# A change to a kernel

A Trainium2 kernel in raw Bass. Each change is traced through the code before it is run; then its result is given, and at the end why.

## The inputs

From the reference program:

~~~python
kernel_name = 'mk_early_fusion_embed_d1_tok_img1024_r4_794f15'
~~~

The reference program's inputs, by name, type and shape:

~~~text
x: float32 [16, 3, 96, 96]
x_txt: int32 [16, 32]
L0_tok_W: float32 [256, 768]
L0_tok_b: float32 [256]
L0_txt_weight_l: float32 [32000, 128]
L0_txt_weight_r: float32 [128, 256]
L0_attn_W_q: float32 [256, 1024]
L0_attn_W_k: float32 [256, 1024]
L0_attn_W_v: float32 [256, 1024]
L0_attn_W_gate: float32 [256, 1024]
L0_attn_b_gate: float32 [1024]
L0_attn_W_o: float32 [1024, 256]
L0_ffn_Wg: float32 [256, 8]
L0_ffn_W1: float32 [8, 256, 512]
L0_ffn_b1: float32 [8, 512]
L0_ffn_W2: float32 [8, 512, 256]
L0_ffn_b2: float32 [8, 256]
~~~

## The kernel

This version passes the check below. Parts that the changes do not touch are left out, as marked.

~~~python
from contextlib import ExitStack
import numpy as np
import concourse.bass as bass
from concourse import mybir
F32 = mybir.dt.float32
F32R = mybir.dt.float32r
I32 = mybir.dt.int32
U32 = mybir.dt.uint32
ALU = mybir.AluOpType
ACT = mybir.ActivationFunctionType
AX_X = mybir.AxisListType.X
P = 128
B, NP, NT = 16, 36, 32
T = NP + NT
TOK = B * T
D, PD = 256, 768
# ... lines 17 to 19 left out
HP = H // 2
E, FH = 8, 512
DC, PC, FC = D // P, PD // P, FH // P
HALF = TOK // 2
GB = 4
G = B // GB
# ... lines 26 to 40 left out
    end, at, parts = GT * (g + 1), 0, []
# ... lines 42 to 51 left out
RT = -(-TOK // P)
DUP = RT * P - TOK
PICKS = 2
# ... lines 55 to 67 stand in the diff
        cursor = [16512]
        def sb(name, shape, dt=F32, at=None):
            c = cursor if at is None else at
            t = nc.alloc_sbuf_tensor_at(name, shape, dt, offset=c[0])
            c[0] += -(-int(np.prod(shape[1:])) * 4 // 32) * 32
            assert c[0] <= nc.sbuf_usable_end
            return t
        hT = sb("hT", [P, DC, TOK])
        at_xn = cursor[0]
        xnhi = sb("xnhi", [P, DC, TOK], F32R)
# ... lines 78 to 84 stand in the diff
        ident = sb("ident", [P, P])
        mean_w = sb("mean_w", [P, P])
# ... lines 87 to 90 left out
        u_ok = sb("u_ok", [P, B])
        ok_col = sb("ok_col", [P, 1])
# ... lines 93 to 98 stand in the diff
        steps = sb("steps", [P, E, BN])
        block_start = sb("block_start", [P, NB])
        block_no = sb("block_no", [P, NB, E])
        place = sb("place", [P, P])
        row_no = sb("row_no", [P, RT, PICKS])
        ones_e = sb("ones_e", [P, E])
        spare_no = sb("spare_no", [P, NB])
        top = sb("top", [P, RT, E])
        topi = sb("topi", [P, RT, E], U32)
        low = sb("low", [P, RT, E])
# ... lines 109 to 112 left out
        before = sb("before", [P, E])
# ... lines 114 to 148 left out
        over = [start_w]
# ... lines 150 to 152 left out
        assert PICKS * RT * D <= E * WF
        w2 = sb("w2", [P, E, WF], at=over)
        b2 = sb("b2", [P, E, D], at=over)
        hrow = sb("hrow", [P, RT, D], at=over)
        at_place = sb("at_place", [P, A, P], F32R, at=over)
# ... lines 158 to 165 stand in the diff
        rstd_r = sb("rstd_r", [P, RT], at=over)
# ... lines 167 to 181 stand in the diff
        token = sb("token", [P, NB], at=over)
        spare = sb("spare", [P, NB], at=over)
        gather_u = sb("gather_u", [P, NB], U32, at=over)
# ... lines 185 to 196 left out
        over = [start]
# ... lines 198 to 206 left out
        ps = ctx.enter_context(nc.psum_tensor("ps", [P, 8, 512], F32))
# ... lines 208 to 214 left out
        def squares(c):
            return oT[:, DC * c:DC * (c + 1), 0:HALF]
        def rstd(c):
# ... lines 218 to 223 stand in the diff
            return (token0(r) + P - 1) // GT
        s_idx_in, s_idx, s_gath = sem("s_idx_in"), sem("s_idx"), sem("s_gath")
        s_emb_in = [sem(f"s_emb_in{i}") for i in range(EP + 1)]
        s_wr, s_wo, s_wg = sem("s_wr"), sem("s_wo"), sem("s_wg")
        s_const = sem("s_const")
        s_gt_mm, s_gt = sem("s_gt_mm"), sem("s_gt")
        s_patch_mm, s_text_mm, s_emb, s_txt = sem("s_patch_mm"), sem("s_text_mm"), sem("s_emb"), sem("s_txt")
        s_mean, s_xc, s_sq, s_var, s_std = sem("s_mean"), sem("s_xc"), sem("s_sq"), sem("s_var"), sem("s_std")
        s_rstd, s_xn, s_xnhi, s_xnlo = sem("s_rstd"), sem("s_xn"), sem("s_xnhi"), sem("s_xnlo")
        s_wload = [sem("s_wload0"), sem("s_wload1")]
        s_whi, s_wlo = sem("s_whi"), sem("s_wlo")
        s_proj, s_exp, s_u, s_scan, s_ku = sem("s_proj"), sem("s_exp"), sem("s_u"), sem("s_scan"), sem("s_ku")
        s_uok, s_qraw, s_a, s_qa = sem("s_uok"), sem("s_qraw"), sem("s_a"), sem("s_qa")
        s_vmm, s_vev, s_pmm, s_p, s_omm, s_o = (sem(n) for n in ("s_vmm", "s_vev", "s_pmm", "s_p", "s_omm", "s_o"))
        s_wv, s_wvhi, s_wvlo = sem("s_wv"), sem("s_wvhi"), sem("s_wvlo")
# ... lines 239 to 246 stand in the diff
        s_prob, s_exps, s_share, s_place, s_entry, s_tabmm, s_owner, s_tab = (
            sem(n) for n in ("s_prob", "s_exps", "s_share", "s_place", "s_entry", "s_tabmm", "s_owner", "s_tab"))
        s_w1, s_w2, s_bias, s_w1hi, s_w1lo, s_xthi = (
            sem(n) for n in ("s_w1", "s_w2", "s_bias", "s_w1hi", "s_w1lo", "s_xthi"))
        s_gx = [sem(f"s_gx{i}") for i in range(XG)]
        s_tx, s_xt, s_up, s_hb, s_th, s_hr, s_dn, s_yb = (
            sem(n) for n in ("s_tx", "s_xt", "s_up", "s_hb", "s_th", "s_hr", "s_dn", "s_yb"))
        s_gw, s_gset, s_gproj, s_gread, s_gterm, s_gbc, s_gdone = (
            sem(n) for n in ("s_gw", "s_gset", "s_gproj", "s_gread", "s_gterm", "s_gbc", "s_gdone"))
        s_link, s_link2, s_first, s_causal = sem("s_link"), sem("s_link2"), sem("s_first"), sem("s_causal")
        block = ctx.enter_context(nc.Block())
        def early(n, count):
            return isinstance(n, int) and n < count
        def proj_done(hp, mat, c):
# ... lines 261 to 267 stand in the diff
                return FIRST
            return {} if hp // 2 + 1 >= IT else ODD if hp % 2 else EVEN
        @block.sync
        def _(sp):
            sp.dma_start(idx_i[:], x_idx).then_inc(s_idx_in, 16)
            for i in range(EP):
                k = slice(i * PC // EP, (i + 1) * PC // EP)
                sp.dma_start(wtok[:, k], w_tok[:, k]).then_inc(s_emb_in[i], 16)
                sp.dma_start(pt[:, 0, k], patches[0, :, k]).then_inc(s_emb_in[i], 16)
# ... lines 277 to 289 stand in the diff
                sp.dma_start(wv[:], w_v[k]).then_inc(s_wv, 16)
            load_value_weights(1)
            for hp in range(1, HP):
                if hp + 1 < HP:
                    sp.wait_ge(s_wlo, hp)
                    sp.dma_start(wraw[(hp + 1) % 2][:], w_attn[hp + 1, :, 0:WA + 1]).then_inc(s_wload[(hp + 1) % 2], 16)
# ... lines 296 to 298 left out
                for e in (hp - 1,) if hp < HP - 1 else (hp - 1, hp):
                    sp.dma_start(w1[:, e], w_1[:, e]).then_inc(s_w1, 16)
            sp.wait_ge(s_ok, 1)
            in_range = sp.value_load(ok_sum[0:1, 0:1], min_val=0, max_val=P)
            with sp.If(in_range < P):
                with sp.Fori(0, HP) as hp:
                    sp.wait_ge(s_gdone, hp + 1)
                    sp.dma_start(gw[:], w_attn[bass.ds(hp, 1)].rearrange("o p n -> (o p) n")
                                 ).then_inc(s_gw, 16)
            sp.wait_ge(s_way, 1)
            sp.wait_ge(s_o, 4 * HP)
            sp.dma_start(w2[:], w_2).then_inc(s_w2, 16)
            sp.dma_start(b2[:], b_2.to_broadcast([P, E * D])).then_inc(s_bias, 16)
            for r in range(RT):
                sp.wait_ge(s_norm, r + 1)
                p0 = DUP if r == RT - 1 else 0
                for i in range(PICKS):
                    at = i * TOK + token0(r)
                    sp.dma_start(xrows[at + p0:at + P], xrow[p0:P, r]).then_inc(s_xrows, 16)
            sp.wait_ge(s_xrows, 16 * PICKS * RT)
            for i in range(NY):
                sp.wait_ge(s_scat[i], 16 * len(range(i, NB, NY)))
# ... lines 321 to 342 left out
        def _(pe):
# ... lines 344 to 353 left out
            def embed_text(c):
                if c == 0:
                    pe.wait_ge(s_const, 5)
                    pe.wait_ge(s_gath, 16 * G)
# ... lines 358 to 366 left out
            def mean(c):
                pe.wait_ge(s_emb, c + 1)
                pe.wait_ge(s_txt, c + 1)
# ... lines 370 to 374 left out
            def variance(c):
                pe.wait_ge(s_sq, c + 1)
                for j in range(2):
                    for m in range(DC):
# ... lines 379 to 384 stand in the diff
            def project(hp, par, mat, c):
                k = proj_slot(hp, mat, c)
# ... lines 387 to 389 left out
                three(pe, [ps[:, 2 * k + j, 0:GT] for j in range(2)], pairs).then_inc(s_proj, 1)
            def first_projections():
# ... lines 392 to 397 stand in the diff
                pe.wait_ge(s_wvlo, 1)
                first_values(0)
# ... lines 400 to 409 left out
            def value_tiles(j, bank):
                for q in range(2 if j < VC - 1 else 1):
                    r = 2 * j + q
                    w = P if r < VT - 1 else VTAIL
                    tok = slice(r * P, r * P + w)
# ... lines 415 to 435 left out
            def mix(a, par, g, bank=7):
                pe.wait_ge(s_p, 4 * a + g + 1)
                pe.wait_ge(s_vev, VC * (a // 2) + g + 2)
                if early(a, HP) and a == HP - 1 and g:
                    pe.wait_ge(s_o, 4 * a + g - 1)
                elif not (early(a, 1) and g == 0):
                    pe.wait_ge(s_o, 4 * a + g)
                new = GT * g
                for r, t0, t1, at in PARTS[g]:
                    for lo, hi in ((t0, min(new, t1)), (max(new, t0), t1)):
                        for h in range(2 if lo < hi else 0):
                            last = pe.matmul(ps[DK * h:DK * (h + 1), bank, lo - GT * g:hi - GT * g],
                                             vt[(a // 2) % 2][:, r, par * P + DK * h:par * P + DK * (h + 1)],
                                             pb[g % 2][:, h, at + lo - t0:at + hi - t0],
                                             start=r == 2 * g, stop=r == 2 * g + 2)
                    new = max(new, t1)
                last.then_inc(s_omm, 1)
            def pair_step(hp):
# ... lines 454 to 458 left out
                if early(hp, 2):
                    pe.wait_ge(s_exp, 2)
# ... lines 461 to 472 stand in the diff
                chunk(1)
                pe.wait_ge(s_exp, 2 * hp + 2)
                project(hp, par, KEY, 1)
                mix(hp - 1, 1 - par, 0)
# ... lines 477 to 490 left out
            embed_patches(1)
            embed_text(0)
# ... lines 493 to 502 stand in the diff
            mix(HP - 2, 0, G - 1)
            pe.wait_ge(s_okcol, 1)
            pe.wait_ge(s_vev, VC * IT)
# ... lines 506 to 521 stand in the diff
            pair_scores(HP - 1, 1, 0)
            out_part(1, 0, HP - 1)
            mix(HP - 1, 1, 0, bank=6)
            pair_scores(HP - 1, 1, 1)
            out_part(2, 0, 4)
# ... lines 527 to 534 left out
            def general():
                with pe.Fori(0, HP) as hp:
# ... lines 537 to 548 left out
                    with pe.Fori(0, T) as d:
                        pe.wait_ge(s_gterm, T * hp + d + 1)
# ... lines 551 to 555 left out
            pe.wait_ge(s_ok, 1)
            in_range = pe.value_load(ok_sum[0:1, 0:1], min_val=0, max_val=P)
# ... lines 558 to 654 stand in the diff
                    buf, count = b % XG, 16 * (b // XG + 1)
                pe.wait_ge(s_gx[buf], count)
                if not early(b, 2):
# ... lines 658 to 684 left out
            def down(b, par):
# ... lines 686 to 689 left out
                for j in range(FC):
                    last = pe.matmul(ps[:, 5 + par, 0:D], hr[par][:, j * P:(j + 1) * P],
                                     w2[:, bass.ds(e, 1), j * D:(j + 1) * D].rearrange("p o n -> p (o n)"),
                                     start=(j == 0), stop=(j == FC - 1))
                last.then_inc(s_dn, 1)
            def block_step(b, par, buf=None, count=None):
                up(b + 1, 1 - par)
# ... lines 697 to 710 stand in the diff
            pe.wait_ge(s_hrow, RT)
            turn_x(0, 0)
# ... lines 713 to 730 left out
        def _(act):
# ... lines 732 to 742 left out
            def deviation(c):
                act.wait_ge(s_var, c + 1)
                act.activation(banks(deviation_at(c)), slot(2 * c), ACT.Sqrt, bias=eps[:]).then_inc(s_std, 1)
# ... lines 746 to 750 left out
            def split_pair(hp, par, wload):
# ... lines 752 to 755 left out
                act.activation(bneg[par][:], wraw[par][:, WA:WA + 1], ACT.Copy, scale=-1.0).then_inc(s_whi, 1)
            def split_values(k):
# ... lines 758 to 760 left out
                act.activation(wvhi[:], wv[:], ACT.Copy).then_inc(s_wvhi, 1)
            def evacuate_gate(hp, par, c):
                tok = slice(c * HALF, (c + 1) * HALF)
                act.wait_ge(s_whi, hp + 1)
                act.wait_ge(s_proj, proj_done(hp, GATE, c))
                if not early(hp, 1):
                    act.wait_ge(s_scan, 2 * hp - 1 + c)
                later = u_g[:, tok].rearrange("p (b t) -> p b t", t=T)[:, :, 1:T]
                act.activation(u_g[:, tok].rearrange("p (j b t) -> p j b t", j=2, t=T)[:, :, :, 1:T],
                               slot(proj_slot(hp, GATE, c)).rearrange("p j (b t) -> p j b t", t=T)[:, :, :, 1:T],
                               ACT.Exp, bias=bneg[par][:], scale=-1.0).then_inc(s_exp, 1)
                act.wait_ge(s_exp, 2 * hp + 1 + c)
                act.activation(later, later, ACT.Copy, bias=1.0).then_inc(s_u, 1)
            def evacuate_q(hp, c):
# ... lines 775 to 777 left out
                act.activation(half(qraw, c), slot(proj_slot(hp, QUERY, c)), ACT.Copy).then_inc(s_qraw, 1)
            def evacuate_values(k, j, bank=6):
# ... lines 780 to 783 left out
                else:
                    act.activation(vt[k % 2][0:VTAIL, 2 * j], ps[0:VTAIL, bank, 0:VW], ACT.Copy).then_inc(s_vev, 1)
            def evacuate_o(a, g, bank=7):
                act.wait_ge(s_omm, 4 * a + g + 1)
                act.activation(oT[:, a, g * GT:(g + 1) * GT], ps[:, bank, 0:GT], ACT.Copy
                               ).then_inc(s_o, 1)
            def pair_step(hp):
                par, chunks = hp % 2, value_chunks(hp)
                def chunk(at):
# ... lines 793 to 801 stand in the diff
                evacuate_o(hp - 1, 0)
# ... lines 803 to 810 left out
            def split_expert(e):
                act.activation(w1hi[:, e], w1[:, e], ACT.Copy).then_inc(s_w1hi, 1)
            act.wait_ge(s_const, 4)
# ... lines 814 to 851 left out
            def general():
                with act.Fori(0, HP) as hp:
                    act.wait_ge(s_gw, 16 * hp + 16)
                    act.wait_ge(s_gdone, hp + 1)
                    act.activation(gneg[:], gw[:, WA:WA + 1], ACT.Copy, scale=-1.0).then_inc(s_gset, 1)
# ... lines 857 to 865 left out
            def relu(b, par):
# ... lines 867 to 871 left out
                for j in range(FC):
                    col = b1[:, bass.ds(e, 1), j:j + 1].rearrange("p o n -> p (o n)")
                    last = act.activation(hr[par][:, j * P:(j + 1) * P], ps[:, 3 + par, j * P:(j + 1) * P], ACT.Relu,
                                          bias=col)
                last.then_inc(s_hr, 1)
            load_table(ACT.Sqrt)
            def deviation_of(r):
                act.wait_ge(s_mom, r + 1)
# ... lines 880 to 924 stand in the diff
            act.wait_ge(s_owner, 1)
# ... lines 926 to 934 left out
        def _(dve):
            links = [0]
            def link(ins):
                links[0] += 1
                ins.then_inc(s_link, 1)
                dve.wait_ge(s_link, links[0])
# ... lines 941 to 948 left out
            def embed_text(c):
# ... lines 950 to 954 left out
                last.then_inc(s_txt, 1)
            def centre(c):
                dve.wait_ge(s_mean, c + 1)
                dve.wait_ge(s_emb, c + 1)
                dve.wait_ge(s_txt, c + 1)
# ... lines 960 to 965 stand in the diff
                dve.wait_ge(s_rstd, c + 1)
                dve.wait_ge(s_sq, c + 1)
                for m in range(DC):
                    last = dve.tensor_tensor(xc[:, c, m, :], xc[:, c, m, :], rstd(c), ALU.mult)
                last.then_inc(s_xn, 1)
            def split_stream(c):
                dve.wait_ge(s_xnhi, c + 1)
                tok = slice(c * HALF, (c + 1) * HALF)
                dve.tensor_tensor(xnlo[:, :, tok], xc[:, c], xnhi[:, :, tok].bitcast(F32), ALU.subtract
                                  ).then_inc(s_xnlo, 1)
            def scan(hp, c):
# ... lines 977 to 979 left out
                dve.tensor_tensor_scan(U[:, c * HALF:(c + 1) * HALF], u_g[:, c * HALF:(c + 1) * HALF], first[:],
                                       1.0, ALU.mult, ALU.add).then_inc(s_scan, 1)
            def decay_keys(hp, par, c):
# ... lines 983 to 986 left out
                dve.tensor_tensor(half(kU[par][:, 0:TOK], c), slot(proj_slot(hp, KEY, c)), half(U, c), ALU.mult).then_inc(s_ku, 1)
            def in_bounds(hp):
                dve.wait_ge(s_uok, hp + 1)
                dve.scalar_tensor_tensor(u_ok[:], U[:].rearrange("p (b t) -> p b t", t=T)[:, :, T - 1], U_LIMIT,
                                         u_ok[:], ALU.is_le, ALU.mult).then_inc(s_uok, 1)
# ... lines 992 to 995 left out
            def mask(a, g, bank=4):
# ... lines 997 to 1000 left out
                dve.tensor_tensor(pb[g % 2][:, :, 0:PW[g]].bitcast(U32), ps[:, bank:bank + 2, 0:PW[g]].bitcast(U32), keep,
                                  ALU.bitwise_and).then_inc(s_p, 1)
# ... lines 1003 to 1016 left out
            embed_text(0)
# ... lines 1018 to 1024 stand in the diff
            for i in range(2):
                dve.memset(kU[i][:, TOK:VT * P], 0.0)
                dve.memset(vt[i][VTAIL:P, VT - 1], 0.0)
            dve.wait_ge(s_const, 6)
            dve.tensor_scalar(causal[:].bitcast(I32), causal[:], -1.0, None, ALU.mult)
# ... lines 1030 to 1045 left out
            def general():
# ... lines 1047 to 1056 left out
                with dve.Fori(0, HP) as hp:
# ... lines 1058 to 1067 left out
                    with dve.Fori(0, T, 2) as d:
                        for i in range(2):
                            dve.tensor_tensor(gprod[:], gq[:], gk[i][:], ALU.mult).then_inc(s_gterm, 1)
# ... lines 1071 to 1075 left out
                            dve.wait_ge(s_gbc, T * hp + d + i + 1)
# ... lines 1077 to 1081 left out
                    dve.tensor_copy(oT[:, bass.ds(hp, 1), :], gsum[:].unsqueeze(1))
                    dve.drain().then_inc(s_gdone, 1)
            in_range = dve.value_load(ok_sum[0:1, 0:1], min_val=0, max_val=P)
            with dve.If(in_range < P):
                general()
# ... lines 1087 to 1093 stand in the diff
                link(dve.reciprocal(rstd_r[:, r:r + 1], std[:, r:r + 1]))
                dve.wait_ge(s_mom, r + 1)
# ... lines 1096 to 1108 stand in the diff
                dve.wait_ge(s_count, r + n)
                dve.wait_ge(s_pick, r + n)
                dve.tensor_tensor(rank_e[:, 0:PICKS * n], rank[:, a],
                                  pick[:, r:r + n].bitcast(F32).rearrange("p r i e -> p (r i) e"), ALU.mult
# ... lines 1113 to 1158 stand in the diff
            link(dve.tensor_reduce(blocks[:, 1:1 + E], more[:], AX_X, ALU.add))
            link(dve.tensor_tensor_scan(before[:], ones_e[:], blocks[:, 0:E], 0.0, ALU.mult, ALU.add))
            find_places(RT - 1, 1)
# ... lines 1162 to 1168 stand in the diff
                dve.tensor_tensor(in_block[:, a], block_start[:].unsqueeze(1).to_broadcast([P, RT, NB]),
                                  border[:, a].unsqueeze(2).to_broadcast([P, RT, NB]), ALU.is_equal).then_inc(s_entry, 1)
            link(dve.tensor_tensor(passed[:], before[:].unsqueeze(1).to_broadcast([P, NB, E]), block_no[:], ALU.is_le))
# ... lines 1172 to 1183 stand in the diff
                link(dve.reciprocal(rs[:, 0, :], rs[:, 0, :]))
                link(dve.tensor_tensor(pr[:], pr[:], rs[:, 0, :].unsqueeze(2).to_broadcast([P, RT, E]), ALU.mult))
                link(dve.tensor_tensor(rs[:, 1, :], pr[:, :, 0], pr[:, :, 1], ALU.add))
                link(dve.reciprocal(rs[:, 1, :], rs[:, 1, :]))
# ... lines 1188 to 1190 left out
            def copy_x(b, par):
# ... lines 1192 to 1194 left out
                dve.tensor_copy(xthi[par][:], ps[:, 7 * par, 0:D]).then_inc(s_xthi, 1)
# ... lines 1196 to 1245 left out
        def _(pool):
# ... lines 1247 to 1302 left out
            def scale_q(hp, par):
                for c in range(2):
# ... lines 1305 to 1308 left out
                    tok = slice(c * HALF, (c + 1) * HALF)
# ... lines 1310 to 1331 left out
            def gather(b):
                if b >= XG:
                    pool.wait_ge(s_tx, b - XG + 1)
                pool.indirect_dma_start(out=xg[b % XG][:], out_offset=None, in_=xrows,
                                        in_offset=bass.IndirectOffsetOnAxis(ap=gather_u[:, b:b + 1], axis=0),
                                        bounds_check=PICKS * TOK - 1).then_inc(s_gx[b % XG], 16)
# ... lines 1338 to 1343 left out
            pool.wait_ge(s_tab, 1)
            pool.wait_ge(s_xrows, 16 * PICKS * RT)
            for b in range(XG + 2):
                gather(b)
            pool.wait_ge(s_tab, 2)
# ... lines 1349 to 1352 left out
def kernel(x, x_txt, L0_tok_W, L0_tok_b, L0_txt_weight_l, L0_txt_weight_r, L0_attn_W_q, L0_attn_W_k, L0_attn_W_v,
# ... lines 1354 to 1359 left out
    def rows(w, n):
        w = a(w)
        return w.reshape(n, P, w.shape[-1]).transpose(1, 0, 2)
# ... lines 1363 to 1365 left out
    arrays = {
        "x_idx": c(a(x_txt).reshape(G, P).T),
        "patches": c(runs.transpose(0, 3, 2, 1)),
        "w_tok": c(rows(a(L0_tok_W).T, PC)),
        "b_tok": c(a(L0_tok_b).reshape(DC, P).T),
        "w_l": c(a(L0_txt_weight_l)),
        "w_r": c(a(L0_txt_weight_r)),
# ... lines 1373 to 1378 stand in the diff
        "b_1": c(a(L0_ffn_b1).reshape(E, FC, P).transpose(2, 0, 1)),
        "b_2": a(L0_ffn_b2).reshape(1, E * D),
    }
    nc = bacc.Bacc("TRN2", target_bir_lowering=False, num_devices=1)
    ins = {n: nc.dram_tensor(n, v.shape, mybir.dt.from_np(v.dtype), kind="ExternalInput").ap()
           for n, v in arrays.items()}
    out = nc.dram_tensor("out", (TOK, D), F32, kind="ExternalOutput").ap()
    xrows = nc.dram_tensor("xrows", (PICKS * TOK, D), F32, kind="Internal").ap()
    yrows = nc.dram_tensor("yrows", (PICKS * TOK + NB * P, D), F32, kind="Internal").ap()
# ... lines 1388 to 1390 left out
~~~

## The check

Each version is built for the chip and then run in the instruction-level simulator with its race detector on. The run must end, and the outputs must be finite and agree with the reference within bounds. A version can fail by a data race, a semaphore race, a deadlock, NaN or inf, wrong values, a read of memory that it has not written, or a refusal by the build. The simulator fills memory that was never written with NaN and refuses most reads of bytes that still belong to an earlier tile. The race detector takes semaphore waits and drains, with what follows from them, as order. Queue order serves between TensorE's matmuls and transposes, except in the row-tile case below; on another engine it does not order a compute instruction's write after an earlier compute instruction's read, whatever the distance. It also counts as data races, when nothing orders them, two engines on one PSUM bank and 32-partition quadrant, reads included; two matmuls from different row tiles of one tiling mode into one bank and quadrant; and two Pool instructions in which different Q7 cores both read or both write the same 16 partitions, the cores being counted from each operand's start partition. A wait on an engine's compute instruction covers its earlier compute instructions. Most reads of SBUF or PSUM bytes last written under another tensor's name are refused, padding included.

## Change 1, to the kernel above

~~~diff
--- before.py
+++ after.py
@@ -55,13 +55,15 @@
 A = PICKS * RT
 NB = (PICKS * TOK - E) // P + E
 BN = -(-TOK // P)
-OPB = (0, 1, 2, 3, 5)
+OPB = (0, 1, 2, 3, 5, 4)
+OW = D + E
+LG = slice(P, P + E)
 XG = 3
 NY = 4
 COMB = ((0, 3), (3, 6), (6, 8), (8, 9))
 UNROLL = 2 * XG
 assert (NB - 6) % UNROLL == 0
-def build(nc, x_idx, patches, w_tok, b_tok, w_l, w_r, w_attn, w_v, w_o, w_gate, w_1, w_2, b_1, b_2, out, xrows, yrows):
+def build(nc, x_idx, patches, w_tok, b_tok, w_l, w_r, w_attn, w_v, w_o, w_ot, w_gate, w_1, w_2, b_1, b_2, out, xrows, yrows):
     with ExitStack() as ctx:
         def sem(name):
             return ctx.enter_context(nc.semaphore(name))
@@ -78,7 +80,7 @@
         xnlo = sb("xnlo", [P, DC, TOK], F32R)
         start_o = cursor[0]
         oT = sb("oT", [P, HP, TOK])
-        wo = sb("wo", [P, HP, D])
+        wo = sb("wo", [P, HP, OW])
         end_o = cursor[0]
         causal = sb("causal", [P, sum(PW)])
         first = sb("first", [P, HALF])
@@ -93,6 +95,7 @@
         ok_sum = sb("ok_sum", [1, 1], I32)
         b1 = sb("b1", [P, E, FC])
         wg = sb("wg", [P, DC, E])
+        own = sb("own", [P, DC, P + E])
         tri = sb("tri", [P, P], F32R)
         ones_m = sb("ones_m", [P, P], F32R)
         expert_no = sb("expert_no", [P, RT, PICKS, E])
@@ -158,8 +161,9 @@
         assert over[0] <= start_hi
         over = [at_xn]
         xrow = sb("xrow", [P, RT, D], at=over)
-        xT = [sb(f"xT{i}", [P, D], at=over) for i in range(2)]
         pick = sb("pick", [P, RT, PICKS, E], F32R, at=over)
+        prev = sb("prev", [P, RT, E], F32R, at=over)
+        pair_e = sb("pair_e", [P, E], at=over)
         spread = [sb(f"spread{i}", [P, 6], at=over) for i in range(2)]
         moments = sb("moments", [P, RT, 2], at=over)
         std = sb("std", [P, RT], at=over)
@@ -167,15 +171,13 @@
         shift = sb("shift", [P, RT], at=over)
         rank_e = sb("rank_e", [P, 2 * PICKS, E], at=over)
         rank_f = sb("rank_f", [P, A], at=over)
-        rank_i = sb("rank_i", [P, A], I32, at=over)
-        place_i = sb("place_i", [P, A], I32, at=over)
         place_of = sb("place_of", [P, A], at=over)
+        high = sb("high", [P, A], at=over)
         assert over[0] <= start_o
         over = [start_o]
         more = sb("more", [P, E, BN], at=over)
         base_e = sb("base_e", [P, A, E], at=over)
         base = sb("base", [P, A], at=over)
-        high = sb("high", [P, A], at=over)
         border = sb("border", [P, A], at=over)
         in_block = sb("in_block", [P, A, NB], F32R, at=over)
         table = sb("table", [P, NB], at=over)
@@ -218,6 +220,11 @@
             return oT[:, 2 * DC + c, 0:HALF]
         def deviation_at(c):
             return oT[:, 2 * DC + 2 + c, 0:HALF]
+        wot = oT[:, 0:4, HALF:HALF + 512]
+        def summed(r):
+            return ps[:, OPB[r % len(OPB)], 0:2 * (P + E)].rearrange("p (c n) -> p c n", n=P + E)[:, :, 0:P]
+        def gated(r):
+            return ps[:, OPB[r % len(OPB)], LG]
         def token0(r):
             return min(r * P, TOK - P)
         def last_group(r):
@@ -239,8 +246,8 @@
         s_okcol, s_okmm, s_ok, s_way = sem("s_okcol"), sem("s_okmm"), sem("s_ok"), sem("s_way")
         s_op, s_mom, s_std2, s_shift, s_norm, s_hrow = (
             sem(n) for n in ("s_op", "s_mom", "s_std2", "s_shift", "s_norm", "s_hrow"))
-        s_turn, s_xT, s_lgmm, s_pick, s_count, s_ranked = (
-            sem(n) for n in ("s_turn", "s_xT", "s_lgmm", "s_pick", "s_count", "s_ranked"))
+        s_pick, s_prev, s_count, s_ranked = (sem(n) for n in ("s_pick", "s_prev", "s_count", "s_ranked"))
+        s_wot, s_gmean, s_own, s_wogmm, s_wog = (sem(n) for n in ("s_wot", "s_gmean", "s_own", "s_wogmm", "s_wog"))
         s_xrows, s_out = sem("s_xrows"), sem("s_out")
         s_yin, s_comb = [sem(f"s_yin{i}") for i in range(len(COMB))], sem("s_comb")
         s_scat = [sem(f"s_scat{i}") for i in range(NY)]
@@ -261,7 +268,7 @@
             return MATS * c + mat + 1 if early(hp, 1) else 2 * MATS * hp + 2 * mat + c + 1
         def proj_slot(hp, mat, c):
             return {GATE: 0, KEY: 1, QUERY: 3}[mat] if early(hp, 1) else c
-        EVEN, ODD = {2: 0, 4: 1, 5: 2}, {3: 3, 5: 4}
+        EVEN, ODD = {3: 0, 4: 1, 5: 2}, {3: 3, 5: 4}
         FIRST = {1: 0, 2: 1, 3: 2, 4: 3, 5: 4}
         def value_chunks(hp):
             if hp == 1:
@@ -277,13 +284,16 @@
                 if i == 0:
                     sp.dma_start(wr[:], w_r).then_inc(s_wr, 16)
                     sp.dma_start(btok[:], b_tok).then_inc(s_wr, 16)
+                    sp.dma_start(wg[:], w_gate).then_inc(s_wg, 16)
             sp.dma_start(pt[:, 1], patches[1]).then_inc(s_emb_in[EP], 16)
             for hp in range(2):
                 sp.dma_start(wraw[hp][:], w_attn[hp, :, 0:WA + 1]).then_inc(s_wload[hp], 16)
                 if hp == 0:
                     sp.dma_start(wv[:], w_v[0]).then_inc(s_wv, 16)
-            sp.dma_start(wo[:], w_o).then_inc(s_wo, 16)
-            sp.dma_start(wg[:], w_gate).then_inc(s_wg, 16)
+            sp.dma_start(wot, w_ot).then_inc(s_wot, 16)
+            for m in range(DC):
+                o = m * (P + E)
+                sp.dma_start(wo[:, :, o:o + P], w_o[:, :, m * P:(m + 1) * P]).then_inc(s_wo, 16)
             sp.dma_start(b1[:], b_1).then_inc(s_bias, 16)
             def load_value_weights(k):
                 sp.wait_ge(s_wvlo, k)
@@ -379,6 +389,20 @@
                         last = pe.matmul(ps[:, 4 * c + j, 0:GT], mean_w[:], banks(squares(c)[:, m, :])[:, j, :],
                                          start=(m == 0), stop=(m == DC - 1))
                 last.then_inc(s_var, 1)
+            def gate_means():
+                pe.wait_ge(s_wg, 16)
+                pe.wait_ge(s_txt, 1)
+                for m in range(DC):
+                    last = pe.matmul(ps[:, 2, 0:E], mean_w[:], wg[:, m, :], start=(m == 0), stop=(m == DC - 1))
+                last.then_inc(s_gmean, 1)
+            def gate_of_heads():
+                pe.wait_ge(s_own, 1)
+                pe.wait_ge(s_wot, 16)
+                for a in range(HP):
+                    for m in range(DC):
+                        last = pe.matmul(ps[:, 2, (1 + a) * E:(2 + a) * E], wot[:, 2 * m + a // 4, a % 4 * P:(a % 4 + 1) * P],
+                                         own[:, m, P * (1 - m):P * (1 - m) + E], start=(m == 0), stop=(m == DC - 1))
+                last.then_inc(s_wogmm, 1)
             def keep_warm(n, bank):
                 for _ in range(n):
                     pe.matmul(ps[:, bank, :], mean_w[:], first[:, 0:512], start=True, stop=True)
@@ -392,6 +416,7 @@
                 pe.wait_ge(s_wlo, 1)
                 pe.wait_ge(s_xnlo, 1)
                 project(0, 0, GATE, 0)
+                pe.wait_ge(s_wog, 1)
                 project(0, 0, KEY, 0)
                 project(0, 0, QUERY, 0)
                 pe.wait_ge(s_std, 2)
@@ -461,12 +486,12 @@
                     pe.wait_ge(s_ku, 2)
                 pe.wait_ge(s_qraw, 2 * hp - 1)
                 project(hp, par, GATE, 0)
-                if not early(hp, 2):
-                    mix(hp - 2, par, G - 1)
                 pe.wait_ge(s_qraw, 2 * hp)
                 project(hp, par, GATE, 1)
                 if early(hp, 2):
                     pe.wait_ge(s_vev, VC)
+                else:
+                    mix(hp - 2, par, G - 1)
                 pair_scores(hp - 1, 1 - par, 0)
                 pe.wait_ge(s_exp, 2 * hp + 1)
                 project(hp, par, KEY, 0)
@@ -493,10 +518,12 @@
             embed_text(1)
             mean(0)
             mean(1)
+            gate_means()
             pe.wait_ge(s_const, 6)
             variance(0)
             variance(1)
-            keep_warm(7, 7)
+            keep_warm(3, 7)
+            gate_of_heads()
             first_projections()
             for hp in range(1, HP):
                 pair_step(hp)
@@ -506,16 +533,15 @@
             pe.matmul(ps[0:1, 6, 0:1], ok_col[:, 0:1], ones[:, 0:1], start=True, stop=True).then_inc(s_okmm, 1)
             def out_part(r, a0, a1):
                 tok, bank = slice(token0(r), token0(r) + P), OPB[r % len(OPB)]
-                if a0 == 0:
-                    if r >= len(OPB):
-                        pe.wait_ge(s_hrow, r - len(OPB) + 1)
-                    for m in range(DC):
-                        pe.matmul(ps[:, bank, m * P:(m + 1) * P], hT[:, m, tok], ident[:], start=(m == 0), stop=False)
+                if a0 == 0 and r >= len(OPB):
+                    pe.wait_ge(s_hrow, r - len(OPB) + 1)
                 for a in range(a0, a1):
-                    last = pe.matmul(ps[:, bank, 0:D], oT[:, a, tok], wo[:, a, :], start=False, stop=(a == HP - 1))
+                    last = pe.matmul(ps[:, bank, 0:OW], oT[:, a, tok], wo[:, a, :], start=(a == 0), stop=(a == HP - 1))
+                    for m in range(DC if a == 0 else 0):
+                        pe.matmul(ps[:, bank, m * P:m * P + P + E], hT[:, m, tok], own[:, m, :], start=False, stop=False)
                 if a1 == HP:
                     last.then_inc(s_op, 1)
-            pe.wait_ge(s_wo, 16)
+            pe.wait_ge(s_wo, 16 * DC)
             pe.wait_ge(s_qraw, 2 * HP)
             pe.wait_ge(s_o, 4 * (HP - 2) + 2)
             out_part(0, 0, HP - 1)
@@ -558,97 +584,51 @@
             with pe.If(in_range < P):
                 for r in range(4):
                     tok = slice(token0(r), token0(r) + P)
-                    pe.matmul(ps[:, OPB[r], 0:D], oT[:, 0, tok], wo[:, 0, :], start=False, stop=True)
+                    pe.matmul(ps[:, OPB[r], 0:OW], oT[:, 0, tok], wo[:, 0, :], start=False, stop=True)
                 general()
                 pe.wait_ge(s_way, 1)
                 for r in range(4):
                     out_part(r, 0, HP - 1)
-            def turn(r):
-                pe.wait_ge(s_norm, r + 1)
-                if r >= 1:
-                    pe.wait_ge(s_xT, r)
-                for m in range(DC):
-                    o = m * P
-                    last = pe.transpose(ps[:, 4, o:o + P], xrow[:, r, m * P:(m + 1) * P], ident[:])
-                last.then_inc(s_turn, 1)
-            def logits(r):
-                pe.wait_ge(s_xT, r + 1)
-                if r >= 1:
-                    pe.wait_ge(s_pick, r)
-                for m in range(DC):
-                    last = pe.matmul(ps[:, 6, r * E:(r + 1) * E], xT[r % 2][:, m * P:(m + 1) * P], wg[:, m, :],
-                                     start=(m == 0), stop=(m == DC - 1))
-                last.then_inc(s_lgmm, 1)
             def count(r):
                 pe.wait_ge(s_pick, r + 1)
+                if r >= 1:
+                    pe.wait_ge(s_prev, r)
                 if r >= 2:
                     pe.wait_ge(s_ranked, r - r % 2)
                 lo = PICKS * r * E
                 def add(matrix, moved, c0, c1, start, stop=False):
                     return pe.matmul(ps[:, 7, lo + c0 * E:lo + c1 * E], matrix[:], moved, start=start, stop=stop)
                 def all_of(q, i, c0, c1, start=False, stop=False):
-                    add(ones_m, pick[:, q, i:i + 1].to_broadcast([P, c1 - c0, E]), c0, c1, start, stop)
+                    return add(ones_m, pick[:, q, i:i + 1].to_broadcast([P, c1 - c0, E]), c0, c1, start, stop)
                 n = PICKS if r < RT - 1 else PICKS + 1
-                for q in range(r):
-                    for i in range(PICKS):
-                        all_of(q, i, 0, n, start=(q == i == 0))
-                if r == 0:
-                    add(tri, pick[:, r, 0:1], 0, 1, start=True, stop=True)
-                all_of(r, 0, 1, n, start=(r == 0))
-                if r == RT - 1:
+                if r > 0:
+                    add(ones_m, prev[:, r:r + 1].to_broadcast([P, n, E]), 0, n, True)
+                add(tri, pick[:, r], 0, PICKS, r == 0)
+                if n > PICKS:
                     all_of(r, 1, PICKS, n)
-                c0 = 1 if r == 0 else 0
-                add(tri, pick[:, r, c0:PICKS], c0, PICKS, False, stop=True).then_inc(s_count, 1)
-            pe.wait_ge(s_wg, 16)
+                all_of(r, 0, 1, n, stop=True).then_inc(s_count, 1)
             pe.wait_ge(s_const, 7)
             pe.wait_ge(s_o, 4 * HP)
             pe.wait_ge(s_p, 4 * HP)
             pe.wait_ge(s_way, 1)
             for r in range(4):
                 out_part(r, HP - 1, HP)
-            out_part(4, 0, 4)
-            turn(0)
-            out_part(4, 4, HP)
-            turn(1)
-            out_part(5, 0, 2)
-            logits(0)
-            turn(2)
-            out_part(5, 2, 4)
-            logits(1)
+            out_part(4, 0, HP)
             count(0)
-            out_part(5, 4, HP)
-            turn(3)
             count(1)
-            out_part(6, 0, 2)
-            logits(2)
-            out_part(6, 2, 4)
-            turn(4)
-            logits(3)
+            out_part(5, 0, HP)
             count(2)
-            out_part(6, 4, HP)
             count(3)
-            out_part(7, 0, 2)
-            turn(5)
-            logits(4)
-            out_part(7, 2, 4)
-            logits(5)
+            out_part(6, 0, HP)
             count(4)
+            out_part(7, 0, 4)
+            count(5)
             out_part(7, 4, HP)
-            turn(6)
-            count(5)
-            out_part(8, 0, 2)
-            logits(6)
-            out_part(8, 2, 4)
-            turn(7)
             count(6)
-            out_part(8, 4, 6)
-            logits(7)
-            out_part(8, 6, HP)
+            out_part(8, 0, 4)
             count(7)
-            pe.wait_ge(s_hrow, 6)
-            keep_warm(1, 0)
-            turn(8)
-            logits(8)
+            out_part(8, 4, HP)
+            keep_warm(1, 6)
             count(8)
             def turn_x(b, par, buf=None, count=None):
                 if isinstance(b, int):
@@ -697,14 +677,14 @@
                 turn_x(b + 2, par, buf, count)
                 turn_h(b, par)
                 down(b - 1, 1 - par)
-            keep_warm(3, 0)
+            keep_warm(3, 6)
             for a in range(A):
                 if a % RT == 0:
                     pe.wait_ge(s_entry, a // RT + 1)
                 pe.wait_ge(s_place, a + 1)
-                last = pe.matmul(ps[:, 6, 0:NB], at_place[:, a, :], in_block[:, a], start=(a == 0), stop=(a == A - 1))
+                last = pe.matmul(ps[:, 0, 0:NB], at_place[:, a, :], in_block[:, a], start=(a == 0), stop=(a == A - 1))
             last.then_inc(s_tabmm, 1)
-            keep_warm(4, 0)
+            keep_warm(4, 6)
             pe.wait_ge(s_owner, 1)
             pe.wait_ge(s_w1lo, E)
             pe.wait_ge(s_w2, 16)
@@ -793,9 +773,9 @@
                     if at in chunks:
                         evacuate_values(hp // 2 + 1, chunks[at])
                 evacuate_gate(hp, par, 0)
+                evacuate_gate(hp, par, 1)
                 if not early(hp, 2):
                     evacuate_o(hp - 2, G - 1)
-                evacuate_gate(hp, par, 1)
                 if hp + 1 < HP:
                     split_pair(hp + 1, 1 - par, 16 * ((hp + 1) // 2 + 1))
                 chunk(1)
@@ -880,45 +860,18 @@
                 act.activation(std[:, r:r + 1], moments[:, r, 1:2], ACT.Sqrt, bias=eps[:]).then_inc(s_std2, 1)
             def normalise_of(r):
                 act.wait_ge(s_shift, r + 1)
-                act.activation(xrow[:, r], ps[:, OPB[r % len(OPB)], 0:D], ACT.Identity, bias=shift[:, r:r + 1],
+                act.activation(xrow[:, r].rearrange("p (c n) -> p c n", n=P), summed(r), ACT.Identity, bias=shift[:, r:r + 1],
                                scale=rstd_r[:, r:r + 1]).then_inc(s_norm, 1)
             def keep_row(r):
-                act.activation(hrow[:, r], ps[:, OPB[r % len(OPB)], 0:D], ACT.Copy).then_inc(s_hrow, 1)
-            def keep_turned(r):
-                act.wait_ge(s_turn, r + 1)
-                if r >= 2:
-                    act.wait_ge(s_lgmm, r - 1)
-                act.activation(xT[r % 2][:], ps[:, 4, 0:D], ACT.Copy).then_inc(s_xT, 1)
+                act.activation(hrow[:, r].rearrange("p (c n) -> p c n", n=P), summed(r), ACT.Copy).then_inc(s_hrow, 1)
             deviation_of(0)
-            for r in range(4):
+            for r in range(RT):
                 if r < 3:
                     deviation_of(r + 1)
+                if r >= 4:
+                    deviation_of(r)
                 normalise_of(r)
                 keep_row(r)
-            keep_turned(0)
-            keep_turned(1)
-            deviation_of(4)
-            normalise_of(4)
-            keep_row(4)
-            keep_turned(2)
-            keep_turned(3)
-            deviation_of(5)
-            normalise_of(5)
-            keep_row(5)
-            keep_turned(4)
-            deviation_of(6)
-            normalise_of(6)
-            keep_row(6)
-            keep_turned(5)
-            keep_turned(6)
-            deviation_of(7)
-            normalise_of(7)
-            keep_row(7)
-            keep_turned(7)
-            deviation_of(8)
-            normalise_of(8)
-            keep_turned(8)
-            keep_row(8)
             load_table(ACT.Exp)
             act.wait_ge(s_prob, 1)
             act.activation(pr[:], low[:], ACT.Exp).then_inc(s_exps, 1)
@@ -960,6 +913,17 @@
                 for m in range(DC):
                     last = dve.tensor_tensor(banks(xc[:, c, m, :]), half(hT, c, (m,)), slot(2 * c), ALU.subtract)
                 last.then_inc(s_xc, 1)
+            def centre_gate():
+                dve.wait_ge(s_gmean, 1)
+                dve.wait_ge(s_const, 5)
+                for m in range(DC):
+                    dve.tensor_copy(own[:, m, E * m:E * m + P], ident[:])
+                    last = dve.tensor_tensor(own[:, m, P * (1 - m):P * (1 - m) + E], wg[:, m, :], ps[:, 2, 0:E], ALU.subtract)
+                last.then_inc(s_own, 1)
+            def keep_gate_of_heads():
+                dve.wait_ge(s_wogmm, 1)
+                dve.wait_ge(s_wo, 16 * DC)
+                dve.tensor_copy(wo[:, :, LG], ps[:, 2, E:(1 + HP) * E].rearrange("p (a e) -> p a e", e=E)).then_inc(s_wog, 1)
             def normalise(c):
                 dve.wait_ge(s_std, c + 1)
                 dve.reciprocal(rstd(c), deviation_at(c)).then_inc(s_rstd, 1)
@@ -1018,7 +982,9 @@
             embed_text(1)
             centre(0)
             centre(1)
+            centre_gate()
             normalise(0)
+            keep_gate_of_heads()
             split_stream(0)
             normalise(1)
             split_stream(1)
@@ -1087,7 +1053,7 @@
             dve.drain().then_inc(s_way, 1)
             def take_moments(r):
                 dve.wait_ge(s_op, r + 1)
-                link(dve.bn_stats(spread[r % 2][:], ps[:, OPB[r % len(OPB)], 0:D]))
+                link(dve.bn_stats(spread[r % 2][:], summed(r)))
                 dve.bn_aggr(moments[:, r], spread[r % 2][:]).then_inc(s_mom, 1)
             def scale_of(r):
                 dve.wait_ge(s_std2, r + 1)
@@ -1096,13 +1062,21 @@
                 dve.scalar_tensor_tensor(shift[:, r:r + 1], moments[:, r, 0:1], -1.0, rstd_r[:, r:r + 1],
                                          ALU.mult, ALU.mult).then_inc(s_shift, 1)
             def choose(r):
-                dve.wait_ge(s_lgmm, r + 1)
-                logits = ps[:, 6, r * E:(r + 1) * E]
-                link(dve.max(top[:, r, :], logits))
-                link(dve.max_index(topi[:, r, :], top[:, r, :], logits))
+                dve.wait_ge(s_op, r + 1)
+                link(dve.max(top[:, r, :], gated(r)))
+                link(dve.max_index(topi[:, r, :], top[:, r, :], gated(r)))
                 dve.tensor_tensor(pick[:, r], expert_no[:, r],
                                   topi[:, r, 0:PICKS].unsqueeze(2).to_broadcast([P, PICKS, E]), ALU.is_equal
                                   ).then_inc(s_pick, 1)
+            def add_up(r):
+                dve.wait_ge(s_pick, r + 1)
+                picks = pick[:, r].bitcast(F32)
+                if r == 0:
+                    dve.tensor_tensor(prev[:, 1], picks[:, 0], picks[:, 1], ALU.add).then_inc(s_prev, 1)
+                else:
+                    link(dve.tensor_tensor(pair_e[:], picks[:, 0], picks[:, 1], ALU.add))
+                    dve.wait_ge(s_prev, r)
+                    dve.tensor_tensor(prev[:, r + 1], prev[:, r].bitcast(F32), pair_e[:], ALU.add).then_inc(s_prev, 1)
             rank = ps[:, 7, 0:A * E].rearrange("p (a e) -> p a e", e=E)
             def find_places(r, n):
                 a = slice(PICKS * r, PICKS * (r + n))
@@ -1113,46 +1087,34 @@
                                   ).then_inc(s_ranked, n)
                 dve.wait_ge(s_ranked, r + n)
                 link(dve.tensor_reduce(rank_f[:, a], rank_e[:, 0:PICKS * n], AX_X, ALU.add))
-                link(dve.tensor_copy(rank_i[:, a], rank_f[:, a]))
-                link(dve.tensor_scalar(place_i[:, a], rank_i[:, a], P - 1, None, ALU.bitwise_and))
-                link(dve.tensor_copy(place_of[:, a], place_i[:, a]))
+                link(dve.tensor_scalar(high[:, a], rank_f[:, a], 0.5 - P / 2, P * 2.0 ** 23, ALU.add, ALU.add))
+                link(dve.tensor_scalar(high[:, a], high[:, a], P * 2.0 ** 23, None, ALU.subtract))
+                link(dve.tensor_tensor(place_of[:, a], rank_f[:, a], high[:, a], ALU.subtract))
                 for q in range(r, r + n):
                     for i in range(PICKS):
                         k = PICKS * q + i
                         dve.tensor_scalar(at_place[:, k, :], place[:], place_of[:, k:k + 1], row_no[:, q, i:i + 1],
                                           ALU.is_equal, ALU.mult).then_inc(s_place, 1)
             dve.wait_ge(s_const, 7)
-            take_moments(0)
-            take_moments(1)
-            scale_of(0)
-            take_moments(2)
-            scale_of(1)
-            take_moments(3)
-            scale_of(2)
-            scale_of(3)
-            take_moments(4)
-            scale_of(4)
-            choose(0)
-            choose(1)
-            take_moments(5)
-            scale_of(5)
+            def tile(r):
+                take_moments(r)
+                choose(r)
+                scale_of(r)
+                if r < RT - 1:
+                    add_up(r)
+            for r in range(4):
+                tile(r)
             find_places(0, 2)
-            choose(2)
-            choose(3)
-            take_moments(6)
-            scale_of(6)
+            tile(4)
             find_places(2, 2)
-            choose(4)
-            choose(5)
-            take_moments(7)
-            scale_of(7)
+            tile(5)
+            tile(6)
             find_places(4, 2)
-            choose(6)
-            choose(7)
-            take_moments(8)
-            scale_of(8)
+            tile(7)
             find_places(6, 2)
-            choose(8)
+            choose(RT - 1)
+            take_moments(RT - 1)
+            scale_of(RT - 1)
             total = ps[:, 7, A * E:(A + 1) * E].unsqueeze(2).to_broadcast([P, E, BN])
             dve.wait_ge(s_count, RT)
             link(dve.tensor_tensor(more[:], total, steps[:], ALU.is_gt))
@@ -1162,7 +1124,6 @@
             link(dve.tensor_tensor(base_e[:], before[:].unsqueeze(1).to_broadcast([P, A, E]),
                                    pick[:].bitcast(F32).rearrange("p r i e -> p (r i) e"), ALU.mult))
             link(dve.tensor_reduce(base[:], base_e[:], AX_X, ALU.add))
-            link(dve.tensor_tensor(high[:], rank_f[:], place_of[:], ALU.subtract))
             link(dve.scalar_tensor_tensor(border[:], base[:], float(P), high[:], ALU.mult, ALU.add))
             for i in range(PICKS):
                 a = slice(i * RT, (i + 1) * RT)
@@ -1172,12 +1133,13 @@
             link(dve.tensor_reduce(owner[:], passed[:], AX_X, ALU.add))
             dve.tensor_scalar(owner_i[:], owner[:], -1.0, None, ALU.add).then_inc(s_owner, 1)
             dve.wait_ge(s_tabmm, 1)
-            dve.tensor_scalar(gather_u[:], ps[:, 6, 0:NB], -1.0, 0.0, ALU.add, ALU.max).then_inc(s_tab, 1)
-            link(dve.tensor_copy(table[:], ps[:, 6, 0:NB]))
+            dve.tensor_scalar(gather_u[:], ps[:, 0, 0:NB], -1.0, 0.0, ALU.add, ALU.max).then_inc(s_tab, 1)
+            link(dve.tensor_copy(table[:], ps[:, 0, 0:NB]))
             link(dve.tensor_scalar(spare[:], table[:], 0.5, 1.0, ALU.is_lt, ALU.mult))
             link(dve.scalar_tensor_tensor(spare[:], spare_no[:], 1.0, spare[:], ALU.add, ALU.mult))
             dve.scalar_tensor_tensor(scatter_u[:], table[:], -1.0, spare[:], ALU.add, ALU.add).then_inc(s_tab, 1)
-            dve.tensor_tensor(low[:], top[:], top[:, :, 0:1].to_broadcast([P, RT, E]), ALU.subtract).then_inc(s_prob, 1)
+            link(dve.tensor_tensor(low[:], top[:], top[:, :, 0:1].to_broadcast([P, RT, E]), ALU.subtract))
+            dve.tensor_tensor(low[:], low[:], rstd_r[:].unsqueeze(2).to_broadcast([P, RT, E]), ALU.mult).then_inc(s_prob, 1)
             def weigh():
                 dve.wait_ge(s_exps, 1)
                 link(dve.tensor_reduce(rs[:, 0, :], pr[:], AX_X, ALU.add))
@@ -1373,6 +1335,7 @@
         "w_attn": np.concatenate(mats, axis=2),
         "w_v": c(a(L0_attn_W_v).reshape(DC, P, IT, VW).transpose(2, 1, 0, 3)),
         "w_o": c(rows(L0_attn_W_o, HP)),
+        "w_ot": c(rows(a(L0_attn_W_o).T, DC).reshape(P, 4, 512)),
         "w_gate": c(rows(L0_ffn_Wg, DC)),
         "w_1": c(a(L0_ffn_W1).reshape(E, DC, P, FH).transpose(2, 0, 1, 3).reshape(P, E, WF)),
         "w_2": c(a(L0_ffn_W2).reshape(E, FC, P, D).transpose(2, 0, 1, 3).reshape(P, E, WF)),
~~~

### Trace

**Step 1. Hunks in order.**
- Constants: `OPB` gains bank 4; `OW`=264; `LG`=128:136; argument `w_ot`.
- SBUF: `wo` becomes [P,8,264]. `own`, `prev`, `pair_e` are new. `xT`, `rank_i`, `place_i` go. `high` moves.
- Views: `wot` in `oT`; `summed`, `gated` in PSUM.
- Semaphores: turn, xT and lgmm go; `s_prev`, `s_wot`, `s_gmean`, `s_own`, `s_wogmm`, `s_wog` come. The `EVEN` key 2 becomes 3.
- SP: `wg` loads earlier, then `wot`, and `wo` in two DMAs.
- PE: `gate_means`, `gate_of_heads` (bank 2), a later `mix`, new `out_part`, new `count`, no turns or logits, table in bank 0.
- ACT: `evacuate_gate` order, strided reads, one tile loop.
- DVE: `centre_gate`, `keep_gate_of_heads`, `choose` from the output bank, `add_up`, new `high`/`place_of`, `low` scaled by `rstd_r`.
- Host: `w_ot`.

**Step 2. Column layout.** `wo` DMAs fill 0:128 and 136:264; `wo[:, :, LG]` fills 128:136. For m=0, `own` has ident at 0:128 and gate at 128:136, output at 0. For m=1, gate is at 0:8 and ident at 8:136, output at 128. Both line up. N=264 fits one bank. `start=(a == 0)` covers all 264 columns, so the `own` matmuls accumulate.

**Step 3. Are the gate weights right?** `w_ot[p, 2m+a//4, (a%4)*128+j]` is w_o[a*128+j, m*128+p], as `gate_of_heads` indexes it. Centred weights remove the mean, and `low` is multiplied by `rstd_r`; the algebra holds. `wot` covers columns 544:1056 of 1088, while the printed scratch views stop at HALF=544. Other early aliases of `oT` are left out.

**Step 4. Bank 2 early.** `mean(1)` waits for `s_emb` 2 and `s_txt` 2 before `gate_means`. DVE reads after `s_gmean`, PE writes again after `s_own`, DVE reads after `s_wogmm`, and KEY (banks 2,3) waits for `s_wog`. Each turn of the bank has a semaphore.

**Step 5. Can DVE and ACT meet in an output bank?** The Trainium skill's PSUM page counts even two reads of one bank and quadrant as a collision. `tile(r)` links `max` and `max_index` before `scale_of` raises `s_shift`; ACT waits `s_shift, r + 1`. The last tile also chooses before scaling. Reuse for r=6,7,8 (banks 0,1,2) waits for `s_hrow` 1,2,3. Bank 4 for r=5 follows `s_p` 4*HP. Ordered.

**Step 6. Deadlock?**
- `tile(0)` needs `s_op` 1 and ACT's `deviation_of(0)`. `find_places(0,2)` needs `s_count` 2, which needs picks 2 and `s_prev` 1.
- Middle: `count(4)` needs `s_pick` 5, `s_prev` 4, `s_ranked` 4; `find_places(2,2)` comes before `tile(5)`. `tile(6)` needs `out_part(6)`, whose own wait is only `s_hrow` 1.
- `count(6)` needs `s_ranked` 6 from `find_places(4,2)`, after `tile(6)`.
- Last: `count(8)` needs `s_pick` 9, `s_prev` 8, `s_ranked` 8, all reachable.

No cycle is found in this chain.

**Step 7. Counting.** `prev[:,1]` is the picks of tile 0 and each later entry adds `pair_e`. For r=0: column 0 is tri·pick0, column 1 is tri·pick1 + ones·pick0. For r=8, column 2 gets prev + pick1 + pick0, the total. The rewrite of `pair_e` follows links of the next `tile`, which cover the earlier read. The ranks are still small integers starting at the bottom of the range.

**Step 8. Is the rounding trick equal to `rank & 127`?** The lines are `tensor_scalar(high, rank_f, 0.5 - P / 2, P * 2.0 ** 23, ALU.add, ALU.add)` and then the subtraction of the same constant. The constant is 128·2^23 = 2^30.
- At and above 2^30 the fp32 spacing is 2^(30−23)=128. Just below 2^30, in binade [2^29, 2^30), it is 64.
- rank 127: 63.5 is added to 2^30 and rounds to 2^30; high=0, place 127. Right.
- rank 128: 64.5 rounds up to 128; place 0. Right.
- rank 40: −23.5 lies between −64 and 0, nearer 0; high=0. Right.
- rank 10: −53.5 is nearer −64; high=−64, place_of=74. Wrong: 0 and 10 are needed.
- rank 0: −63.5 goes to −64; place 64. Wrong.

Every rank from 0 to 31 (sum −63.5 to −32.5) takes −64. The vector page gives fp32 compute, so no wider intermediate rescues it; even a wider one would round the same way on the write of `high`.

**Step 9. Do such ranks occur?** `rank` comes from counts of picks alone, times the one-hot `pick`, so each expert's first picks have ranks below 32, whether `tri` is inclusive or not. 2176 picks over 8 experts make this certain.

**Step 10. Consequence.** `border` = base·128 + high is then 64 below a multiple of 128. `in_block` tests `is_equal` against `block_start`; its fill is left out, but the old `high` was always a multiple of 128, so only such borders matched. These picks therefore match no block. They contribute nothing to `table`; the entries at places 0 to 31 of each expert's first block stay 0. Such an entry gives `gather_u`=max(−1,0)=0, and `spare` directs the scatter to a spare row. The token rows of up to 32 picks per expert in `yrows` are thus never scattered.

**Step 11. What is met then?** `yrows` is an Internal DRAM tensor of PICKS*TOK + NB*P rows, later loaded under `s_yin` and combined. The printed lines show no other fill of it. Unwritten rows hold NaN in the simulator, so the load under `s_yin` meets NaN. The load lines are left out.

**Step 12. Remaining places.**
- `keep_warm` in bank 6 follows the reads behind `s_ok` and `s_o`.
- The table in bank 0 follows tile 6, whose ACT reads are behind `s_hrow` 7; `s_place` and `s_entry` come from DVE after `scale_of(8)` only. `s_entry` follows `s_std2` 9, which ACT raises after `keep_row(7)`, so bank 0 is free.
- `bn_stats` with a [P,2,128] input is one legality risk; the Trainium skill does not say.

**Step 13. Weighing.** Synchronisation appears closed. The magic constant at an exact power of two is certain to misplace ranks 0 to 31 on every schedule. The forecast is that rows of `yrows` stay unwritten and surface as NaN when they are loaded for the combine. A report as a read of unwritten memory is the near alternative, and finite wrong values a lesser one.

Verdict before the run: it produces NaN or inf (chance of passing: 4 in 100).

### Result

The version failed with a data race.

~~~text
PsumBankConflict: PSUM bank conflict (core 0): PE WRITE(ps) and the earlier DVE READ(ps) both use PSUM bank 0, partitions 0-31, and nothing orders them: the earlier instruction is DVE instruction #272 and engine PE is only synchronized with DVE instructions through #271.
Prior Instruction I-4672 : DVE TensorCopy out=[dt.float32@table_145_set:[[24, 128], [1, 24]]] in=[dt.float32@ps_set:[[4096, 128], [1, 24]]]  update:S[s_link]++1
Current Instruction I-2263 :  PE Matmult wait:S[s_gx0]>=16 out=[dt.float32@ps_set:[[4096, 128], [1, 128]]] in=[dt.float32@ident_56_set:[[128, 128], [1, 128]], dt.float32@xg0_153_set:[[256, 128], [1, 128]]] start_tensor_calc=True stop_tensor_calc=True is_transpose=True tile_size=(128, 128) tile_position=(0, 0) 
~~~

## Trying a fix

PE's transpose from `xg0` in `turn_x(0, 0)` writes bank 0 while DVE #272, `tensor_copy(table[:], ps[:, 0, 0:NB])`, may still read it. Its wait `s_gx0` >= 16 follows the gather, `s_tab` 1 and the `gather_u` instruction, #271; the copy comes after that. The change set this off by moving the table from bank 6 to bank 0. A repair must put every bank 0 read before `s_tab` 1. Copying first and forming `gather_u` from `table` does so; bank 6 now serves `keep_warm(4, 6)`, so moving the table back alone would collide there. Separately, step 8 holds: below 2^30 the spacing is 64, so ranks 0 to 31 get `high` = -64. The constant 1.5·2^30 has spacing 128 on both sides.

~~~diff
--- before.py
+++ after.py
@@ -1088,6 +1088,6 @@
                 dve.wait_ge(s_ranked, r + n)
                 link(dve.tensor_reduce(rank_f[:, a], rank_e[:, 0:PICKS * n], AX_X, ALU.add))
-                link(dve.tensor_scalar(high[:, a], rank_f[:, a], 0.5 - P / 2, P * 2.0 ** 23, ALU.add, ALU.add))
-                link(dve.tensor_scalar(high[:, a], high[:, a], P * 2.0 ** 23, None, ALU.subtract))
+                link(dve.tensor_scalar(high[:, a], rank_f[:, a], 0.5 - P / 2, 1.5 * P * 2.0 ** 23, ALU.add, ALU.add))
+                link(dve.tensor_scalar(high[:, a], high[:, a], 1.5 * P * 2.0 ** 23, None, ALU.subtract))
                 link(dve.tensor_tensor(place_of[:, a], rank_f[:, a], high[:, a], ALU.subtract))
                 for q in range(r, r + n):
@@ -1134,6 +1134,6 @@
             dve.tensor_scalar(owner_i[:], owner[:], -1.0, None, ALU.add).then_inc(s_owner, 1)
             dve.wait_ge(s_tabmm, 1)
-            dve.tensor_scalar(gather_u[:], ps[:, 0, 0:NB], -1.0, 0.0, ALU.add, ALU.max).then_inc(s_tab, 1)
             link(dve.tensor_copy(table[:], ps[:, 0, 0:NB]))
+            dve.tensor_scalar(gather_u[:], table[:], -1.0, 0.0, ALU.add, ALU.max).then_inc(s_tab, 1)
             link(dve.tensor_scalar(spare[:], table[:], 0.5, 1.0, ALU.is_lt, ALU.mult))
             link(dve.scalar_tensor_tensor(spare[:], spare_no[:], 1.0, spare[:], ALU.add, ALU.mult))
~~~

The only read of the table's bank now precedes the instruction that raises `s_tab` 1, and `link` orders that instruction after the copy. The gather and `s_gx0` carry this order to PE. No count or allocation changes. With the new constant, sums from -63.5 to 63.5 round to 0 and 64.5 rounds to 128, as the old mask required. The remaining risk lies in left-out aliases, such as the later read of `rstd_r`, and in output bounds for the regrouped gate arithmetic. Chance of passing: 77 in 100.

The patched version passed the check.

The run confirms that the race is gone and no other fault shows in the check; the patched version was not run on a chip. The swap cures the race: `table` and `gather_u` both come from one bank read that ends before `s_tab` reaches 1. The try's "must" is too strict: a wait of PE for `s_tab` 2 before `turn_x(0, 0)` would order the copy as well; that was not run. It gives up the gathers' overlap with the table copy and keeps the rest of the change. The need of the new constant is shown by arithmetic, not by a run.

## Why change 1 failed

The deciding rule is that of the check and of the Trainium skill's PSUM page: two engines on one bank and quadrant need an order, reads included. An increment on a compute instruction covers its engine's compute instructions up to its own, not a read issued after it. Before the change the table lay in bank 6, which the first transposes do not write, so the late copy did no harm.

The second fault is one of rounding: fp32 spacing changes at a power of two, so a constant that rounds to multiples of 128 must keep every sum in the binade whose spacing is 128. Before the change the integer `ALU.bitwise_and` with `P - 1` did this work without rounding.

A chip has the hazard too: an overlap raises `PSUM_COLLISION`, and a late copy would read transposed rows. The gather's latency may often hide it; not run.

The trace in hindsight. Step 12 stopped short at "so bank 0 is free". That holds for the table's write, but the step never asked who writes the bank after the table's reads. Printed lines showed it: `copy_x` reads `ps[:, 7 * par, 0:D]`, `turn_x(0, 0)` follows the table on PE, `gather` starts at `pool.wait_ge(s_tab, 1)`, and the table copy comes after that increment. Step 13's "Synchronisation appears closed" rested on this.

Step 12 also says `s_place` comes only after `scale_of(8)`; `find_places(0, 2)` raises it much earlier, and `s_entry` is what holds the first table matmul back that far.

The rounding fault of step 8 holds by arithmetic. The patched version does not have it. The NaN of steps 10 to 13 was never seen in a run: the failing run stopped at a transpose, before any combine, and the patched version mends both faults at once. The `bn_stats` doubt of step 12 closes too, as far as the check goes: the patched version keeps that call.

To carry over. When a PSUM result moves to another bank, find that bank's next user on another engine, a reader included, and check that its wait chain starts after the last read of the result, not after the first of two reads.
